# A change to a kernel

A Trainium2 kernel in Tile for eight cores. Each change is traced through the code before it is run; then its result is given, and at the end why.

## The inputs

From the reference program:

~~~python
kernel_name = 'mk_seq_postln_d1_jaxref_r8_65a276'
~~~

The reference program's inputs, by name, type and shape, before any split over the cores:

~~~text
L0_attn_hidden: bfloat16 [8, 256, 128]
L0_attn_W_in: bfloat16 [128, 1028]
L0_attn_dt_bias: bfloat16 [4]
L0_attn_A_log: bfloat16 [4]
L0_attn_norm_weight: bfloat16 [256]
L0_attn_W_out: bfloat16 [256, 128]
L0_ffn_shared_w1: bfloat16 [128, 512]
L0_ffn_shared_b1: bfloat16 [512]
L0_ffn_shared_w2: bfloat16 [512, 128]
L0_ffn_shared_b2: bfloat16 [128]
L0_ffn_router_w: bfloat16 [128, 8]
L0_ffn_router_b: bfloat16 [8]
L0_ffn_exp_w1: bfloat16 [8, 128, 512]
L0_ffn_exp_b1: bfloat16 [8, 512]
L0_ffn_exp_w2: bfloat16 [8, 512, 128]
L0_ffn_exp_b2: bfloat16 [8, 128]
~~~

## The kernel

This version passes the check below.

~~~python
import ml_dtypes
import numpy as np
from concourse import mybir
BF = mybir.dt.bfloat16
F32 = mybir.dt.float32
I32 = mybir.dt.int32
ACT = mybir.ActivationFunctionType
ALU = mybir.AluOpType
ENG = mybir.EngineType
PI = float(np.pi)
def input_shard_spec():
    return {"L0_attn_hidden": (("core_a", "core_b", "hbm"), None, None)}
def kernel(tc, ins, outs):
    nc = tc.nc
    out = outs[0]
    g = lambda n: ins[n]
    hid, W_in = g("L0_attn_hidden"), g("L0_attn_W_in")
    PE, ACTE, DVE, POOL, SP = nc.tensor, nc.scalar, nc.vector, nc.gpsimd, nc.sync
    u = np.arange(128)
    tri_np = (u[:, None] <= u[None, :]).astype(np.float32)
    mask_np = np.where(u[None, :] < u[:, None], -1e30, 0.0)
    hsel_np = (u[:, None] // 32 == np.arange(4)[None, :]).astype(np.float32)
    cb_np = np.concatenate([tri_np, np.ones((128, 128)), mask_np, hsel_np], axis=1)
    invf = (1.0 / 10000.0 ** (np.arange(32, dtype=np.float32) / 32)) / (2 * np.pi)
    cf_np = np.tile(invf, 4)[:, None].astype(np.float32).view(ml_dtypes.bfloat16)
    cb_d = nc.inline_tensor(np.concatenate([cb_np.astype(ml_dtypes.bfloat16), cf_np], axis=1), name="cb_const")
    with (
        tc.sbuf_pool(name="w", bufs=1) as wp,
        tc.sbuf_pool(name="a", bufs=1) as ap,
        tc.sbuf_pool(name="hs", bufs=4) as hsp,
        tc.psum_pool(name="ps", bufs=1) as ps,
        tc.manual_schedule(engines={ENG.Activation, ENG.DVE, ENG.PE, ENG.Pool, ENG.SP}),
    ):
        TT, TS, STT = DVE.tensor_tensor, DVE.tensor_scalar, DVE.scalar_tensor_tensor
        act, mm = ACTE.activation, PE.matmul
        def T(shape, dt, name):
            return ap.tile(shape, dt, name=name)
        def W(shape, name):
            return wp.tile(shape, BF, name=name)
        def P(shape, dt, name, tag):
            return ps.tile(shape, dt, name=name, tag=tag)
        x = W([128, 2, 128], "x")
        SP.dma_start(out=x[:], in_=hid[0].rearrange("(c p) d -> p c d", p=128))
        cb = W([128, 390], "cb")
        win = W([128, 516], "win")
        win2 = W([128, 512], "win2")
        ACTE.dma_start(out=win[:], in_=W_in[:, 512:1028])
        SP.dma_start(out=win2[:], in_=W_in[:, 0:512])
        SP.dma_start(out=cb[:], in_=cb_d[:, :])
        ACTE.preload_act_table_set("natural_log_exp_and_others")
        identb = W([128, 128], "identb")
        POOL.memset(identb[:], 1.0)
        POOL.affine_select(out=identb[:], in_=identb[:], pattern=[[-1, 128]], compare_op=ALU.is_equal, fill=0.0, base=0, channel_multiplier=1)
        dtb = W([1, 4], "dtb")
        POOL.dma_start(out=dtb[:], in_=g("L0_attn_dt_bias")[None, :])
        alog = W([128, 4], "alog")
        POOL.dma_start(out=alog[:], in_=g("L0_attn_A_log")[None, :].to_broadcast([128, 4]))
        consts = {}
        for nm, v in (("mhalf", -0.5), ("halfpi", PI / 2), ("eps6", 1e-6), ("eps5", 1e-5)):
            t = wp.tile([128, 1], F32, name=nm)
            POOL.memset(t[:], v)
            consts[nm] = t
        mhalf, halfpi, eps6, eps5 = (consts[k] for k in ("mhalf", "halfpi", "eps6", "eps5"))
        w1t = [W([128, 1, 512], "w1s"), W([128, 4, 512], "w1a"), W([128, 4, 512], "w1b")]
        wr = [W([128, 1, 512], "wrs"), W([128, 4, 512], "wra"), W([128, 4, 512], "wrb")]
        srcs = [g("L0_ffn_shared_w1")[None, :, :], g("L0_ffn_exp_w1")[0:4], g("L0_ffn_exp_w1")[4:8]]
        bsrc = [g("L0_ffn_shared_b1")[None, :], g("L0_ffn_exp_b1")[0:4], g("L0_ffn_exp_b1")[4:8]]
        w2t = [W([128, 1, 4, 128], "w2s"), W([128, 4, 4, 128], "w2a"), W([128, 4, 4, 128], "w2b")]
        w2src = [g("L0_ffn_shared_w2")[None, :, :], g("L0_ffn_exp_w2")[0:4], g("L0_ffn_exp_w2")[4:8]]
        wout = W([128, 2, 128], "wout")
        nw = W([128, 2], "nw")
        rwp = W([128, 8], "rwp")
        rwr = W([128, 8], "rwr")
        b2 = W([9, 128], "b2")
        def load_w1(k):
            n = srcs[k].shape[0]
            SP.dma_start(out=w1t[k][0:127], in_=srcs[k][:, 0:127, :].rearrange("e d f -> d e f"))
            SP.dma_start(out=wr[k][:], in_=srcs[k][:, 127, :][None, :, :].to_broadcast([128, n, 512]))
            SP.dma_start(out=w1t[k][127:128], in_=bsrc[k][None, :, :])
        load_w1(0)
        load_w1(1)
        SP.dma_start(out=wout[:], in_=g("L0_attn_W_out").rearrange("(c p) d -> p c d", p=128))
        SP.dma_start(out=nw[:], in_=g("L0_attn_norm_weight").rearrange("(c p) -> p c", p=128))
        SP.dma_start(out=rwp[0:127, :], in_=g("L0_ffn_router_w")[0:127, :])
        SP.dma_start(out=rwr[:], in_=g("L0_ffn_router_w")[127:128, :].to_broadcast([128, 8]))
        SP.dma_start(out=rwp[127:128, :], in_=g("L0_ffn_router_b")[None, :])
        SP.dma_start(out=w2t[0][:], in_=w2src[0].rearrange("e (p j) d -> p e j d", j=4))
        load_w1(2)
        for k in (1, 2):
            SP.dma_start(out=w2t[k][:], in_=w2src[k].rearrange("e (p j) d -> p e j d", j=4))
        SP.dma_start(out=b2[0:8, :], in_=g("L0_ffn_exp_b2")[:, :])
        SP.dma_start(out=b2[8:9, :], in_=g("L0_ffn_shared_b2")[None, :])
        def w1v(e):
            return w1t[0][:, 0, :] if e == 0 else w1t[1 + (e - 1) // 4][:, (e - 1) % 4, :]
        def w2v(e):
            return w2t[0][:, 0] if e == 0 else w2t[1 + (e - 1) // 4][:, (e - 1) % 4]
        def fold(e):
            k, i = (0, 0) if e == 0 else (1 + (e - 1) // 4, (e - 1) % 4)
            eng = DVE if e == 8 else POOL
            eng.tensor_tensor(out=w1t[k][0:127, i, :], in0=w1t[k][0:127, i, :], in1=wr[k][0:127, i, :], op=ALU.subtract)
        tri256, trib = cb[:, 0:256], cb[:, 0:128]
        onesb, maskb, hsel = cb[:, 128:256], cb[:, 256:384], cb[:, 384:388]
        cf = cb[:, 388:390].bitcast(F32)
        ones_row = W([1, 128], "ones_row")
        DVE.memset(ones_row[:], 1.0)
        xT = T([128, 258], BF, "xT")
        DVE.memset(xT[:, 256:258], 0.0)
        x1T = [T([128, 128], BF, f"x1T_{c}") for c in range(2)]
        for c in range(2):
            DVE.memset(x1T[c][96:128, :], 1.0)
        mvx, mx2 = [], []
        def xstats(c):
            st = T([128, 6], F32, f"stx{c}")
            DVE.bn_stats(out=st[:], in_=x[:, c, :])
            mv = T([128, 2], F32, f"mvx{c}")
            DVE.bn_aggr(out=mv[:], in_=st[:])
            m2 = T([128, 1], F32, f"mx2{c}")
            TS(out=m2[:], in0=mv[:, 0:1], scalar1=2.0, scalar2=None, op0=ALU.mult)
            mvx.append(mv)
            mx2.append(m2)
        xt_ps = P([128, 256], BF, "xt_ps", "b0")
        for c in range(2):
            PE.transpose(xt_ps[:, c * 128:(c + 1) * 128], x[:, c, :], identb[:])
        DVE.tensor_copy(out=xT[:, 0:256], in_=xt_ps[:])
        xstats(0)
        dt_ps = P([128, 2, 2, 4], F32, "dt_ps", "b1")
        for sh in range(2):
            for c in range(2):
                mm(dt_ps[:, sh, c, :], lhsT=xT[:, sh + c * 128: sh + c * 128 + 128], rhs=win[:, 512:516],
                   start=(sh == 0 and c == 0), stop=False, skip_group_check=True)
        mm(dt_ps[:], lhsT=ones_row[:], rhs=dtb[0:1, None, None, :].to_broadcast([1, 2, 2, 4]), start=False, stop=True, skip_group_check=True)
        pb = P([128, 2, 256], F32, "pb", "b3")
        pc = P([128, 2, 256], F32, "pc", "b4")
        px = P([128, 2, 256], F32, "px", "b5")
        pz = P([128, 2, 256], F32, "pz", "b6")
        for eo in range(2):
            mm(pb[:, eo, :], lhsT=win[:, eo:256:2], rhs=xT[:, 0:256], start=True, stop=True)
        for eo in range(2):
            mm(pc[:, eo, :], lhsT=win[:, 256 + eo:512:2], rhs=xT[:, 0:256], start=True, stop=True)
        for c in range(2):
            mm(pz[:, c, :], lhsT=win2[:, c * 128:(c + 1) * 128], rhs=xT[:, 0:256], start=True, stop=True)
        vm = T([128, 2, 2, 4], F32, "vm")
        TS(out=vm[:], in0=dt_ps[:], scalar1=40.0, scalar2=None, op0=ALU.min)
        ee = T([128, 2, 2, 4], F32, "ee")
        act(ee[:], vm[:], ACT.Exp)
        ll = T([128, 2, 2, 4], F32, "ll")
        act(ll[:], ee[:], ACT.Ln, bias=1.0)
        eA = T([128, 4], F32, "eA")
        act(eA[:], alog[:], ACT.Exp)
        ACTE.preload_act_table_set("silu_and_others")
        dth = T([128, 2, 4], BF, "dth")
        TT(out=dth[:], in0=dt_ps[:, 0], in1=ll[:, 0], op=ALU.max)
        dt = T([128, 2, 2, 4], F32, "dt")
        TT(out=dt[:], in0=dt_ps[:], in1=ll[:], op=ALU.max)
        dtl = T([128, 2, 4], BF, "dtl")
        TT(out=dtl[:], in0=dt[:, 0], in1=dth[:], op=ALU.subtract)
        eAb = eA[:, None, :].to_broadcast([128, 2, 4])
        dta = T([128, 2, 4], BF, "dta")
        STT(out=dta[:], in0=dt[:, 0], scalar=-1.0, in1=eAb, op0=ALU.mult, op1=ALU.mult)
        ndta = T([128, 2, 4], BF, "ndta")
        TT(out=ndta[:], in0=dt[:, 0], in1=eAb, op=ALU.mult)
        cum = [P([128, 128], F32, f"cum{c}", ["b2", "b0"][c]) for c in range(2)]
        for c in range(2):
            steps = [(t, b) for t in (dth, dtl) for b in range(c + 1)]
            for n, (t, b) in enumerate(steps):
                for h in range(4):
                    mm(cum[c][32 * h:32 * h + 32, :], lhsT=t[:, b, h:h + 1].to_broadcast([128, 32]), rhs=(trib if b == c else onesb),
                       start=(n == 0), stop=(n == len(steps) - 1), skip_group_check=True, tile_position=(0, 32 * h))
        bc = T([128, 2, 4, 128], BF, "bc")
        DVE.tensor_copy(out=bc[:, :, 0:2, :].rearrange("p c e t -> p e c t"), in_=pb[:].rearrange("p e (c t) -> p e c t", c=2))
        act(bc[:, :, 2:4, :].rearrange("p c e t -> p e c t"), pc[:].rearrange("p e (c t) -> p e c t", c=2), ACT.Copy)
        sz = T([128, 2, 256], BF, "sz")
        act(sz[:], pz[:], ACT.Silu)
        sn = [T([128, 128], BF, f"sn{c}") for c in range(2)]
        cs = [T([128, 128], BF, f"cs{c}") for c in range(2)]
        S2PI = 2 * PI * (1 - 2.0 ** -22)
        ki = [T([128, 128], I32, f"ki{c}") for c in range(2)]
        fr = [T([128, 128], F32, f"fr{c}") for c in range(2)]
        fa = [T([128, 128], F32, f"fa{c}") for c in range(2)]
        for c in range(2):
            TS(out=ki[c][:], in0=cum[c][:], scalar1=cf, scalar2=None, op0=ALU.mult)
        for c in range(2):
            STT(out=fr[c][:], in0=cum[c][:], scalar=cf, in1=ki[c][:], op0=ALU.mult, op1=ALU.subtract)
            act(sn[c][:], fr[c][:], ACT.Sin, scale=S2PI)
            STT(out=fa[c][:], in0=fr[c][:], scalar=-1.0, in1=fr[c][:], op0=ALU.mult, op1=ALU.max)
            act(cs[c][:], fa[c][:], ACT.Sin, scale=-S2PI, bias=halfpi[:, 0:1])
        ACTE.preload_act_table_set("natural_log_exp_and_others")
        for c in range(2):
            mm(px[:, c, :], lhsT=xT[:, c * 128:(c + 1) * 128], rhs=win2[:, 256:512], start=True, stop=True)
        D = T([128, 3, 4, 128], BF, "D")
        q_ps = P([128, 2, 4], F32, "q_ps", "b2")
        prod = T([128, 2, 2, 128], BF, "prod")
        def decay(k, tag):
            sb, tb = ((0, 0), (0, 1), (1, 1))[k]
            da = P([128, 4, 128], F32, f"da{k}", tag)
            steps = [(trib, ndta[:, sb, :, None].to_broadcast([128, 4, 128]))]
            if sb == tb:
                steps.append((identb[:], maskb[:, None, :].to_broadcast([128, 4, 128])))
            else:
                steps.append((onesb, dta[:, sb, :, None].to_broadcast([128, 4, 128])))
            for n, (l, r) in enumerate(steps):
                mm(da[:], lhsT=l, rhs=r, start=(n == 0), stop=False, skip_group_check=True)
            for h in range(4):
                mm(da[:, h, :], lhsT=dta[:, tb, h:h + 1].to_broadcast([128, 128]), rhs=trib, start=False, stop=(h == 3), skip_group_check=True)
            return da
        def rope_products(c):
            p1 = T([128, 4, 128], BF, f"p1_{c}")
            p2 = T([128, 4, 128], BF, f"p2_{c}")
            TT(out=p2[:], in0=bc[:, c], in1=sn[c][:, None, :].to_broadcast([128, 4, 128]), op=ALU.mult)
            TT(out=p1[:], in0=bc[:, c], in1=cs[c][:, None, :].to_broadcast([128, 4, 128]), op=ALU.mult)
            return p1, p2
        er = T([128, 2, 2, 128], BF, "er")
        orr = T([128, 2, 2, 128], BF, "orr")
        def rope_sums(c, p1, p2):
            TT(out=er[:, c], in0=p1[:, 0::2, :], in1=p2[:, 1::2, :], op=ALU.subtract)
            TT(out=orr[:, c], in0=p2[:, 0::2, :], in1=p1[:, 1::2, :], op=ALU.add)
        def qprod():
            for c in range(2):
                POOL.tensor_tensor(out=prod[:, c], in0=bc[:, c, 0:2, :], in1=bc[:, c, 2:4, :], op=ALU.mult)
            for c in range(2):
                for eo in range(2):
                    mm(q_ps[:, c, :], lhsT=prod[:, c, eo, :], rhs=hsel, start=(c == 0 and eo == 0), stop=(eo == 1), skip_group_check=True)
        whh = T([128, 2, 4], F32, "whh")
        gq = T([128, 2, 4], F32, "gq")
        xw = T([128, 2, 4, 64], BF, "xw")
        xg = T([128, 2, 4, 64], BF, "xg")
        def weigh(c, dst, wt):
            TT(out=dst[:, c], in0=px[:, c, :].rearrange("p (h q) -> p h q", h=4), in1=wt[:, c, :, None].to_broadcast([128, 4, 64]), op=ALU.mult)
        da0 = decay(0, "b7")
        fold(0)
        qprod()
        da1 = decay(1, "b0")
        POOL.tensor_tensor(out=whh[:], in0=dt[:, 0], in1=dt[:, 1], op=ALU.add)
        POOL.tensor_scalar(out=whh[:], in0=whh[:], scalar1=0.5, scalar2=None, op0=ALU.mult)
        pA = rope_products(0)
        rope_sums(0, *pA)
        STT(out=gq[:], in0=q_ps[:], scalar=-0.5, in1=dt[:, 1], op0=ALU.mult, op1=ALU.mult)
        pB = rope_products(1)
        M = T([128, 3, 4, 128], BF, "M")
        s = [P([128, 3, 128], F32, f"s{h}", ["b3", "b4", "b6", "b1"][h]) for h in range(4)]
        def scores(sb, t0, t1, col):
            for k, t in enumerate((er, orr)):
                for h in range(4):
                    rs = slice(32 * h, 32 * h + 32)
                    mm(s[h][:, col:col + t1 - t0, :], lhsT=t[rs, sb, 0, :], rhs=t[rs, t0:t1, 1, :], start=(k == 0), stop=(k == 1), skip_group_check=True, tile_position=(32 * h, 0))
        fold(1)
        scores(0, 0, 1, 0)
        weigh(0, xw, whh)
        weigh(0, xg, gq)
        act(D[:, 0], da0[:], ACT.Exp)
        act(D[:, 1], da1[:], ACT.Exp)
        yT = [P([128, 2, 128], F32, f"yT{c}", ["b7", "b5"][c]) for c in range(2)]
        def y_first(c):
            for pr in range(2):
                mm(yT[c][:, pr, :], lhsT=xg[:, c, 2 * pr:2 * pr + 2, :], rhs=identb[:], start=(pr == 0), stop=False, skip_group_check=True)
        def y_add(c, blk, sb, h, stop):
            po = slice(64 * (h % 2), 64 * (h % 2) + 64)
            mm(yT[c][po, h // 2, :], lhsT=xw[:, sb, h, :], rhs=M[:, blk, h, :], start=False, stop=stop, skip_group_check=True)
        da2 = decay(2, "b2")
        act(D[:, 2], da2[:], ACT.Exp)
        y_first(0)
        for h in range(4):
            TT(out=M[:, 0, h, :], in0=s[h][:, 0, :], in1=D[:, 0, h, :], op=ALU.mult)
        for h in range(4):
            y_add(0, 0, 0, h, True)
        nwf = wp.tile([128, 2], F32, name="nwf")
        POOL.tensor_copy(out=nwf[:], in_=nw[:])
        wo = W([128, 2, 128], "wo")
        for k in range(2):
            act(wo[:, k, :], wout[:, k, :], ACT.Copy, scale=nwf[:, k:k + 1])
        fold(2)
        MB = lambda h: TT(out=M[:, 1:3, h, :], in0=s[h][:, 1:3, :], in1=D[:, 1:3, h, :], op=ALU.mult)
        yg = [T([128, 2, 128], BF, f"yg{c}") for c in range(2)]
        sq = [T([128, 2, 128], BF, f"sq{c}") for c in range(2)]
        o_ps = [P([128, 128], F32, f"o{c}", ["b0", "b5"][c]) for c in range(2)]
        ss_ps = [P([128, 1], F32, f"ss{c}", ["b2", "b1"][c]) for c in range(2)]
        small = lambda nm: T([128, 1], F32, nm)
        r1 = [T([128, 128], F32, f"r1{c}") for c in range(2)]
        x1b = [T([128, 128], BF, f"x1b{c}") for c in range(2)]
        def gate(c):
            TT(out=yg[c][:], in0=yT[c][:], in1=sz[:, :, c * 128:(c + 1) * 128], op=ALU.mult)
        def oproj(c):
            for k in range(2):
                mm(o_ps[c][:], lhsT=yg[c][:, k, :], rhs=wo[:, k, :], start=(k == 0), stop=(k == 1))
        def sumsq(c):
            for k in range(2):
                mm(ss_ps[c][:], lhsT=sq[c][:, k, :], rhs=onesb[:, 0:1], start=(k == 0), stop=(k == 1))
        def rsqrt_act(src, scale, eps, nm):
            l, r = small("l" + nm), small("r" + nm)
            act(l[:], src, ACT.Ln, scale=scale, bias=eps[:, 0:1])
            act(r[:], l[:], ACT.Exp, scale=-0.5)
            return r
        def rsqrt_pool(src, scale, eps, nm):
            l, r = small("l" + nm), small("r" + nm)
            TS(out=l[:], in0=src, scalar1=scale, scalar2=eps, op0=ALU.mult, op1=ALU.add)
            POOL.tensor_tensor(out=r[:], in0=l[:], in1=mhalf[:], op=ALU.pow)
            return r
        def stats(src, nm):
            st, mv = T([128, 6], F32, f"st{nm}"), T([128, 2], F32, f"mv{nm}")
            DVE.bn_stats(out=st[:], in_=src)
            DVE.bn_aggr(out=mv[:], in_=st[:])
            return mv
        def norm(out_, src, mv, r):
            TS(out=out_, in0=src, scalar1=mv[:, 0:1], scalar2=r[:, 0:1], op0=ALU.subtract, op1=ALU.mult)
        def ostats(c):
            mvo = stats(o_ps[c][:], f"o{c}")
            junk = T([128, 128], BF, f"junk{c}")
            sxo = small(f"sxo{c}")
            STT(out=junk[:], in0=o_ps[c][:], scalar=2.0 / 128, in1=x[:, c, :], op0=ALU.mult, op1=ALU.mult, accum_out=sxo[:])
            nc2 = small(f"nc2{c}")
            STT(out=nc2[:], in0=mvo[:, 0:1], scalar=mx2[c][:, 0:1], in1=sxo[:], op0=ALU.mult, op1=ALU.subtract)
            return mvo, nc2
        def varsum(c, r, mvo, nc2):
            t1, var = small(f"t1{c}"), small(f"var{c}")
            STT(out=t1[:], in0=mvo[:, 1:2], scalar=r[:, 0:1], in1=nc2[:], op0=ALU.mult, op1=ALU.subtract)
            STT(out=var[:], in0=t1[:], scalar=r[:, 0:1], in1=mvx[c][:, 1:2], op0=ALU.mult, op1=ALU.add)
            return var
        def resid(c, r, mvo):
            STT(out=r1[c][:], in0=o_ps[c][:], scalar=r[:, 0:1], in1=x[:, c], op0=ALU.mult, op1=ALU.add)
            m = small(f"m1{c}")
            STT(out=m[:], in0=mvo[:, 0:1], scalar=r[:, 0:1], in1=mvx[c][:, 0:1], op0=ALU.mult, op1=ALU.add)
            return m
        fill_n = [0]
        def fill(n, tag):
            f = P([128, 512], F32, f"fill{fill_n[0]}", tag)
            fill_n[0] += 1
            for _ in range(n):
                mm(f[:], lhsT=identb[:], rhs=win2[:], start=True, stop=True)
        def tr(c, tag):
            xp = P([128, 128], BF, f"x1t{c}", tag)
            PE.transpose(xp[:], x1b[c][:], identb[:])
            DVE.tensor_copy(out=x1T[c][0:127, :], in_=xp[0:127, :])
        fill(2, "b2")
        TT(out=er[:, 1], in0=pB[0][:, 0::2, :], in1=pB[1][:, 1::2, :], op=ALU.subtract)
        gate(0)
        act(sq[0][:], yg[0][:], ACT.Square)
        TT(out=orr[:, 1], in0=pB[1][:, 0::2, :], in1=pB[0][:, 1::2, :], op=ALU.add)
        oproj(0)
        scores(0, 1, 2, 1)
        sumsq(0)
        scores(1, 1, 2, 2)
        rr = rsqrt_act(ss_ps[0][:], 1.0 / 256, eps6, "ra")
        mvo = ostats(0)
        weigh(1, xw, whh)
        var = varsum(0, rr, *mvo)
        m1 = resid(0, rr, mvo[0])
        rr = rsqrt_act(var[:], 1.0, eps5, "la")
        ACTE.preload_act_table_set("gelu_and_others")
        fill(6, "b2")
        MB(0)
        TS(out=x1b[0][:], in0=r1[0][:], scalar1=m1[:, 0:1], scalar2=rr[:, 0:1], op0=ALU.subtract, op1=ALU.mult)
        MB(1)
        tr(0, "b2")
        weigh(1, xg, gq)
        MB(2)
        MB(3)
        fold(3)
        fold(4)
        POOL.tensor_tensor(out=rwp[0:127, :], in0=rwp[0:127, :], in1=rwr[0:127, :], op=ALU.subtract)
        for e in (5, 6, 7):
            fold(e)
        acc = [T([128, 128], F32, f"acc{c}") for c in range(2)]
        every = [wp.tile([64, 8, 256], BF, name=f"every{c}") for c in range(2)]
        items = [(c, e) for c in range(2) for e in range(9)]
        hts = {}
        cbn, cbb = {}, {}
        ybank = {}
        def ffn1(i):
            c, e = items[i]
            hp = P([128, 4, 128], F32, f"h_{c}_{e}", ["b3", "b4", "b6"][i % 3])
            for j in range(4):
                mm(hp[:, j, :], lhsT=w1v(e)[:, j::4], rhs=x1T[c][:], start=True, stop=True)
            ht = hsp.tile([128, 4, 128], BF, name=f"ht_{c}_{e}", tag="ht")
            act(ht[:], hp[:], ACT.Gelu)
            hts[i] = ht
        def ffn2(i):
            c, e = items[i]
            if i == 17:
                ybank[0] = P([128, 2, 128], F32, f"y_{i}", "b5")
            elif i % 2 == 0:
                ybank[0] = P([128, 2, 128], F32, f"y_{i}", ["b7", "b2", "b1"][(i // 2) % 3])
            yp = ybank[0][:, i % 2, :]
            ht = hts.pop(i)
            for j in range(4):
                mm(yp, lhsT=ht[:, j, :], rhs=w2v(e)[:, j, :], start=(j == 0), stop=(j == 3))
            def add():
                if e == 0:
                    TT(out=acc[c][:], in0=yp, in1=x1b[c][:], op=ALU.add)
                else:
                    STT(out=acc[c][:], in0=yp, scalar=cbn[c][:, e - 1:e], in1=acc[c][:], op0=ALU.mult, op1=ALU.add)
            return add
        def router1(c):
            lg = P([128, 8], F32, f"lg{c}", "b0")
            mm(lg[:], lhsT=x1T[c][:], rhs=rwp[:], start=True, stop=True)
            mx = T([128, 8], F32, f"mx{c}")
            DVE.max(out=mx[:], in_=lg[:])
            df = T([128, 8], F32, f"df{c}")
            TS(out=df[:], in0=lg[:], scalar1=mx[:, 0:1], scalar2=None, op0=ALU.subtract)
            th = T([128, 8], F32, f"th{c}")
            act(th[:], df[:], ACT.Tanh, scale=0.5)
            return lg, mx, th
        def router2(c, lg, mx, th):
            om = T([128, 8], F32, f"om{c}")
            zz, se, dn, rc = small(f"zz{c}"), small(f"se{c}"), small(f"dn{c}"), small(f"rc{c}")
            ex = T([128, 8], F32, f"ex{c}")
            em = T([128, 8], F32, f"em{c}")
            cn = T([128, 8], F32, f"cn{c}")
            cx = T([128, 9], BF, f"cx{c}")
            cbn[c], cbb[c] = cn, cx
            POOL.memset(cx[:, 8:9], 1.0)
            TS(out=om[:], in0=th[:], scalar1=-1.0, scalar2=1.0, op0=ALU.mult, op1=ALU.add)
            yield
            DVE.reciprocal(out=om[:], in_=om[:])
            yield
            STT(out=ex[:], in0=th[:], scalar=1.0, in1=om[:], op0=ALU.add, op1=ALU.mult, accum_out=zz[:])
            yield
            STT(out=em[:], in0=lg[:], scalar=mx[:, 1:2], in1=ex[:], op0=ALU.is_ge, op1=ALU.mult, accum_out=se[:])
            yield
            STT(out=dn[:], in0=zz[:], scalar=1e-9, in1=se[:], op0=ALU.mult, op1=ALU.add)
            yield
            DVE.reciprocal(out=rc[:], in_=dn[:])
            yield
            TS(out=cn[:], in0=em[:], scalar1=rc[:, 0:1], scalar2=None, op0=ALU.mult)
            TS(out=cx[:, 0:8], in0=em[:], scalar1=rc[:, 0:1], scalar2=None, op0=ALU.mult)
            yield
        ct = [T([9, 128], BF, f"ct{c}") for c in range(2)]
        def bias2a(c):
            ctp = P([9, 128], BF, f"ctp{c}", "b0")
            PE.transpose(ctp[:], cbb[c][:], identb[:])
            DVE.tensor_copy(out=ct[c][:], in_=ctp[:])
        def bias2b(c):
            by = P([128, 128], F32, f"by{c}", "b0")
            mm(by[:], lhsT=ct[c][:], rhs=b2[:], start=True, stop=True)
            TT(out=acc[c][:], in0=by[:], in1=acc[c][:], op=ALU.add)
        mine = [T([128, 128], BF, f"mine{c}") for c in range(2)]
        def send(c):
            with tc.collective(replica_groups=[list(range(8))], shared_outs=[every[c][:]], sems=1) as col:
                (recv,) = col.sems
                col.remote_dma_broadcast_einops(every[c][:], mine[c][:], remote_sem=recv, repeat="R (a b) f -> S a R (b f)", sizes={"b": 2})
                col.wait_inc(recv, 16, acquire=[every[c][:]])
            SP.dma_start(out=out[:, c * 128:(c + 1) * 128, :].rearrange("r (a b) d -> a r (b d)", b=2), in_=every[c][:])
        adds = {}
        st = {}
        def step(i):
            if i + 2 < len(items):
                ffn1(i + 2)
            adds[i] = ffn2(i)
        ffn1(0)
        ffn1(1)
        lmt = router1(0)
        r2 = router2(0, *lmt)
        y_first(1)
        for h in range(4):
            y_add(1, 1, 0, h, False)
            y_add(1, 2, 1, h, True)
        gate(1)
        TT(out=sq[1][:], in0=yg[1][:], in1=yg[1][:], op=ALU.mult)
        step(0)
        oproj(1)
        sumsq(1)
        xstats(1)
        next(r2)
        rr = rsqrt_pool(ss_ps[1][:], 1.0 / 256, 1e-6, "rb")
        next(r2)
        mvo = ostats(1)
        next(r2)
        step(1)
        next(r2)
        next(r2)
        next(r2)
        var = varsum(1, rr, *mvo)
        next(r2)
        rr2 = rsqrt_pool(var[:], 1.0, 1e-5, "lb")
        m1 = resid(1, rr, mvo[0])
        adds[0]()
        adds[1]()
        step(2)
        TS(out=x1b[1][:], in0=r1[1][:], scalar1=m1[:, 0:1], scalar2=rr2[:, 0:1], op0=ALU.subtract, op1=ALU.mult)
        step(3)
        step(4)
        tr(1, "b5")
        fold(8)
        adds[2]()
        adds[3]()
        step(5)
        lmt = router1(1)
        r2 = router2(1, *lmt)
        adds[4]()
        next(r2)
        step(6)
        next(r2)
        adds[5]()
        next(r2)
        next(r2)
        bias2a(0)
        step(7)
        bias2b(0)
        next(r2)
        adds[6]()
        next(r2)
        adds[7]()
        next(r2)
        step(8)
        step(9)
        adds[8]()
        mv = stats(acc[0][:], "fa")
        adds[9]()
        rr = rsqrt_pool(mv[:, 1:2], 1.0, 1e-5, "fa")
        step(10)
        bias2a(1)
        step(11)
        bias2b(1)
        adds[10]()
        norm(mine[0][:], acc[0][:], mv, rr)
        send(0)
        adds[11]()
        for i in (12, 14):
            step(i)
            step(i + 1)
            adds[i]()
            adds[i + 1]()
        ACTE.preload_act_table_set("natural_log_exp_and_others")
        step(16)
        step(17)
        adds[16]()
        adds[17]()
        mv = stats(acc[1][:], "fb")
        rr = rsqrt_act(mv[:, 1:2], 1.0, eps5, "fb")
        norm(mine[1][:], acc[1][:], mv, rr)
        send(1)
~~~

## The check

Each version is built for the chip and then run in the instruction-level simulator with its race detector on. The run must end, and the outputs must be finite and agree with the reference within bounds. A version can fail by a data race, a semaphore race, a deadlock, NaN or inf, wrong values, a read of memory that it has not written, or a refusal by the build. The simulator fills memory that was never written with NaN and refuses most reads of bytes that still belong to an earlier tile. Tile gives a tile its slot at its first write; tiles of one tag take their slots in the order in which the code first writes them, while other ready work may be reordered; a deadlock over slots is found when the kernel is built.

## Change 1, to the kernel above

~~~diff
--- before.py
+++ after.py
@@ -61,43 +61,56 @@
             POOL.memset(t[:], v)
             consts[nm] = t
         mhalf, halfpi, eps6, eps5 = (consts[k] for k in ("mhalf", "halfpi", "eps6", "eps5"))
-        w1t = [W([128, 1, 512], "w1s"), W([128, 4, 512], "w1a"), W([128, 4, 512], "w1b")]
-        wr = [W([128, 1, 512], "wrs"), W([128, 4, 512], "wra"), W([128, 4, 512], "wrb")]
-        srcs = [g("L0_ffn_shared_w1")[None, :, :], g("L0_ffn_exp_w1")[0:4], g("L0_ffn_exp_w1")[4:8]]
-        bsrc = [g("L0_ffn_shared_b1")[None, :], g("L0_ffn_exp_b1")[0:4], g("L0_ffn_exp_b1")[4:8]]
+        groups = [(1, 2, 3), (4, 5), (6, 7, 8), (0,)]
+        where = {e: (k, i) for k, es in enumerate(groups) for i, e in enumerate(es)}
+        w1t = [W([128, len(es), 512], f"w1_{k}") for k, es in enumerate(groups)]
+        wr = [W([128, len(es), 512], f"wr_{k}") for k, es in enumerate(groups)]
+        w1src = [g("L0_ffn_exp_w1")[es[0] - 1:es[-1]] if es[0] else g("L0_ffn_shared_w1")[None, :, :] for es in groups]
+        b1src = [g("L0_ffn_exp_b1")[es[0] - 1:es[-1]] if es[0] else g("L0_ffn_shared_b1")[None, :] for es in groups]
         w2t = [W([128, 1, 4, 128], "w2s"), W([128, 4, 4, 128], "w2a"), W([128, 4, 4, 128], "w2b")]
         w2src = [g("L0_ffn_shared_w2")[None, :, :], g("L0_ffn_exp_w2")[0:4], g("L0_ffn_exp_w2")[4:8]]
         wout = W([128, 2, 128], "wout")
         nw = W([128, 2], "nw")
-        rwp = W([128, 8], "rwp")
-        rwr = W([128, 8], "rwr")
+        rw = W([128, 8], "rw")
+        rb = W([1, 8], "rb")
         b2 = W([9, 128], "b2")
-        def load_w1(k):
-            n = srcs[k].shape[0]
-            SP.dma_start(out=w1t[k][0:127], in_=srcs[k][:, 0:127, :].rearrange("e d f -> d e f"))
-            SP.dma_start(out=wr[k][:], in_=srcs[k][:, 127, :][None, :, :].to_broadcast([128, n, 512]))
-            SP.dma_start(out=w1t[k][127:128], in_=bsrc[k][None, :, :])
-        load_w1(0)
-        load_w1(1)
+        b1 = W([1, 3, 512], "b1")
+        def load_w1(eng, k, rows):
+            eng.dma_start(out=w1t[k][0:rows], in_=w1src[k][:, 0:rows, :].rearrange("e d f -> d e f"))
+        def load_wr(eng, k):
+            eng.dma_start(out=wr[k][:], in_=w1src[k][:, 127, :][None, :, :].to_broadcast([128, len(groups[k]), 512]))
+        def load_b1(eng, k):
+            eng.dma_start(out=w1t[k][127:128], in_=b1src[k][None, :, :])
+        def load_w2(eng, k):
+            eng.dma_start(out=w2t[k][:], in_=w2src[k].rearrange("e (p j) d -> p e j d", j=4))
         SP.dma_start(out=wout[:], in_=g("L0_attn_W_out").rearrange("(c p) d -> p c d", p=128))
         SP.dma_start(out=nw[:], in_=g("L0_attn_norm_weight").rearrange("(c p) -> p c", p=128))
-        SP.dma_start(out=rwp[0:127, :], in_=g("L0_ffn_router_w")[0:127, :])
-        SP.dma_start(out=rwr[:], in_=g("L0_ffn_router_w")[127:128, :].to_broadcast([128, 8]))
-        SP.dma_start(out=rwp[127:128, :], in_=g("L0_ffn_router_b")[None, :])
-        SP.dma_start(out=w2t[0][:], in_=w2src[0].rearrange("e (p j) d -> p e j d", j=4))
-        load_w1(2)
-        for k in (1, 2):
-            SP.dma_start(out=w2t[k][:], in_=w2src[k].rearrange("e (p j) d -> p e j d", j=4))
+        load_w1(POOL, 0, 128)
+        POOL.dma_start(out=b1[:], in_=b1src[0][None, :, :])
+        POOL.dma_start(out=rw[:], in_=g("L0_ffn_router_w")[:, :])
+        POOL.dma_start(out=rb[:], in_=g("L0_ffn_router_b")[None, :])
+        load_w1(SP, 1, 127)
+        load_wr(SP, 1)
+        load_b1(SP, 1)
+        load_w2(SP, 1)
+        load_w1(SP, 2, 127)
+        load_wr(SP, 2)
+        load_b1(SP, 2)
+        load_w2(SP, 2)
+        load_w1(SP, 3, 127)
+        load_wr(SP, 3)
+        load_b1(SP, 3)
+        load_w2(SP, 0)
         SP.dma_start(out=b2[0:8, :], in_=g("L0_ffn_exp_b2")[:, :])
         SP.dma_start(out=b2[8:9, :], in_=g("L0_ffn_shared_b2")[None, :])
+        load_wr(SP, 0)
         def w1v(e):
-            return w1t[0][:, 0, :] if e == 0 else w1t[1 + (e - 1) // 4][:, (e - 1) % 4, :]
+            return w1t[where[e][0]][:, where[e][1], :]
         def w2v(e):
             return w2t[0][:, 0] if e == 0 else w2t[1 + (e - 1) // 4][:, (e - 1) % 4]
         def fold(e):
-            k, i = (0, 0) if e == 0 else (1 + (e - 1) // 4, (e - 1) % 4)
-            eng = DVE if e == 8 else POOL
-            eng.tensor_tensor(out=w1t[k][0:127, i, :], in0=w1t[k][0:127, i, :], in1=wr[k][0:127, i, :], op=ALU.subtract)
+            k, i = where[e]
+            POOL.tensor_tensor(out=w1t[k][0:127, i, :], in0=w1t[k][0:127, i, :], in1=wr[k][0:127, i, :], op=ALU.subtract)
         tri256, trib = cb[:, 0:256], cb[:, 0:128]
         onesb, maskb, hsel = cb[:, 128:256], cb[:, 256:384], cb[:, 384:388]
         cf = cb[:, 388:390].bitcast(F32)
@@ -106,6 +119,7 @@
         xT = T([128, 258], BF, "xT")
         DVE.memset(xT[:, 256:258], 0.0)
         x1T = [T([128, 128], BF, f"x1T_{c}") for c in range(2)]
+        x1Tf = [T([128, 128], BF, f"x1Tf_{c}") for c in range(2)]
         for c in range(2):
             DVE.memset(x1T[c][96:128, :], 1.0)
         mvx, mx2 = [], []
@@ -123,6 +137,7 @@
             PE.transpose(xt_ps[:, c * 128:(c + 1) * 128], x[:, c, :], identb[:])
         DVE.tensor_copy(out=xT[:, 0:256], in_=xt_ps[:])
         xstats(0)
+        xstats(1)
         dt_ps = P([128, 2, 2, 4], F32, "dt_ps", "b1")
         for sh in range(2):
             for c in range(2):
@@ -203,17 +218,15 @@
             for h in range(4):
                 mm(da[:, h, :], lhsT=dta[:, tb, h:h + 1].to_broadcast([128, 128]), rhs=trib, start=False, stop=(h == 3), skip_group_check=True)
             return da
-        def rope_products(c):
-            p1 = T([128, 4, 128], BF, f"p1_{c}")
-            p2 = T([128, 4, 128], BF, f"p2_{c}")
-            TT(out=p2[:], in0=bc[:, c], in1=sn[c][:, None, :].to_broadcast([128, 4, 128]), op=ALU.mult)
-            TT(out=p1[:], in0=bc[:, c], in1=cs[c][:, None, :].to_broadcast([128, 4, 128]), op=ALU.mult)
-            return p1, p2
+        p1 = [T([128, 4, 128], BF, f"p1_{c}") for c in range(2)]
+        p2 = [T([128, 4, 128], BF, f"p2_{c}") for c in range(2)]
+        def rope_product(eng, c, dst, w):
+            eng.tensor_tensor(out=dst[c][:], in0=bc[:, c], in1=w[c][:, None, :].to_broadcast([128, 4, 128]), op=ALU.mult)
         er = T([128, 2, 2, 128], BF, "er")
         orr = T([128, 2, 2, 128], BF, "orr")
-        def rope_sums(c, p1, p2):
-            TT(out=er[:, c], in0=p1[:, 0::2, :], in1=p2[:, 1::2, :], op=ALU.subtract)
-            TT(out=orr[:, c], in0=p2[:, 0::2, :], in1=p1[:, 1::2, :], op=ALU.add)
+        def rope_sums(eng, c):
+            eng.tensor_tensor(out=er[:, c], in0=p1[c][:, 0::2, :], in1=p2[c][:, 1::2, :], op=ALU.subtract)
+            eng.tensor_tensor(out=orr[:, c], in0=p2[c][:, 0::2, :], in1=p1[c][:, 1::2, :], op=ALU.add)
         def qprod():
             for c in range(2):
                 POOL.tensor_tensor(out=prod[:, c], in0=bc[:, c, 0:2, :], in1=bc[:, c, 2:4, :], op=ALU.mult)
@@ -227,15 +240,19 @@
         def weigh(c, dst, wt):
             TT(out=dst[:, c], in0=px[:, c, :].rearrange("p (h q) -> p h q", h=4), in1=wt[:, c, :, None].to_broadcast([128, 4, 64]), op=ALU.mult)
         da0 = decay(0, "b7")
-        fold(0)
+        wo = W([128, 2, 128], "wo")
+        POOL.tensor_tensor(out=wo[:], in0=wout[:], in1=nw[:, :, None].to_broadcast([128, 2, 128]), op=ALU.mult)
         qprod()
         da1 = decay(1, "b0")
         POOL.tensor_tensor(out=whh[:], in0=dt[:, 0], in1=dt[:, 1], op=ALU.add)
         POOL.tensor_scalar(out=whh[:], in0=whh[:], scalar1=0.5, scalar2=None, op0=ALU.mult)
-        pA = rope_products(0)
-        rope_sums(0, *pA)
+        rope_product(DVE, 0, p2, sn)
+        rope_product(DVE, 0, p1, cs)
+        rope_product(POOL, 1, p1, cs)
+        rope_sums(DVE, 0)
         STT(out=gq[:], in0=q_ps[:], scalar=-0.5, in1=dt[:, 1], op0=ALU.mult, op1=ALU.mult)
-        pB = rope_products(1)
+        rope_product(DVE, 1, p2, sn)
+        rope_sums(POOL, 1)
         M = T([128, 3, 4, 128], BF, "M")
         s = [P([128, 3, 128], F32, f"s{h}", ["b3", "b4", "b6", "b1"][h]) for h in range(4)]
         def scores(sb, t0, t1, col):
@@ -243,7 +260,6 @@
                 for h in range(4):
                     rs = slice(32 * h, 32 * h + 32)
                     mm(s[h][:, col:col + t1 - t0, :], lhsT=t[rs, sb, 0, :], rhs=t[rs, t0:t1, 1, :], start=(k == 0), stop=(k == 1), skip_group_check=True, tile_position=(32 * h, 0))
-        fold(1)
         scores(0, 0, 1, 0)
         weigh(0, xw, whh)
         weigh(0, xg, gq)
@@ -263,12 +279,6 @@
             TT(out=M[:, 0, h, :], in0=s[h][:, 0, :], in1=D[:, 0, h, :], op=ALU.mult)
         for h in range(4):
             y_add(0, 0, 0, h, True)
-        nwf = wp.tile([128, 2], F32, name="nwf")
-        POOL.tensor_copy(out=nwf[:], in_=nw[:])
-        wo = W([128, 2, 128], "wo")
-        for k in range(2):
-            act(wo[:, k, :], wout[:, k, :], ACT.Copy, scale=nwf[:, k:k + 1])
-        fold(2)
         MB = lambda h: TT(out=M[:, 1:3, h, :], in0=s[h][:, 1:3, :], in1=D[:, 1:3, h, :], op=ALU.mult)
         yg = [T([128, 2, 128], BF, f"yg{c}") for c in range(2)]
         sq = [T([128, 2, 128], BF, f"sq{c}") for c in range(2)]
@@ -329,47 +339,54 @@
         def tr(c, tag):
             xp = P([128, 128], BF, f"x1t{c}", tag)
             PE.transpose(xp[:], x1b[c][:], identb[:])
-            DVE.tensor_copy(out=x1T[c][0:127, :], in_=xp[0:127, :])
+            DVE.tensor_copy(out=x1Tf[c][:], in_=xp[:])
+            DVE.tensor_copy(out=x1T[c][0:127, :], in_=x1Tf[c][0:127, :])
         fill(2, "b2")
-        TT(out=er[:, 1], in0=pB[0][:, 0::2, :], in1=pB[1][:, 1::2, :], op=ALU.subtract)
+        for h in range(4):
+            act(xw[:, 1, h, :], px[:, 1, 64 * h:64 * h + 64], ACT.Copy, scale=whh[:, 1, h:h + 1])
+        scores(0, 1, 2, 1)
+        scores(1, 1, 2, 2)
         gate(0)
         act(sq[0][:], yg[0][:], ACT.Square)
-        TT(out=orr[:, 1], in0=pB[1][:, 0::2, :], in1=pB[0][:, 1::2, :], op=ALU.add)
         oproj(0)
-        scores(0, 1, 2, 1)
         sumsq(0)
-        scores(1, 1, 2, 2)
+        MB(0)
         rr = rsqrt_act(ss_ps[0][:], 1.0 / 256, eps6, "ra")
         mvo = ostats(0)
-        weigh(1, xw, whh)
         var = varsum(0, rr, *mvo)
         m1 = resid(0, rr, mvo[0])
         rr = rsqrt_act(var[:], 1.0, eps5, "la")
         ACTE.preload_act_table_set("gelu_and_others")
         fill(6, "b2")
-        MB(0)
+        MB(1)
+        MB(2)
         TS(out=x1b[0][:], in0=r1[0][:], scalar1=m1[:, 0:1], scalar2=rr[:, 0:1], op0=ALU.subtract, op1=ALU.mult)
-        MB(1)
-        tr(0, "b2")
         weigh(1, xg, gq)
-        MB(2)
-        MB(3)
-        fold(3)
-        fold(4)
-        POOL.tensor_tensor(out=rwp[0:127, :], in0=rwp[0:127, :], in1=rwr[0:127, :], op=ALU.subtract)
-        for e in (5, 6, 7):
+        for e in (4, 5, 6):
             fold(e)
         acc = [T([128, 128], F32, f"acc{c}") for c in range(2)]
         every = [wp.tile([64, 8, 256], BF, name=f"every{c}") for c in range(2)]
-        items = [(c, e) for c in range(2) for e in range(9)]
-        hts = {}
+        items = [(c, e) for c in range(2) for e in (1, 2, 3, 4, 5, 6, 7, 8, 0)]
+        hts, hps = {}, {}
         cbn, cbb = {}, {}
         ybank = {}
+        def hbank(i):
+            c, e = items[i]
+            return P([128, 4, 128], F32, f"h_{c}_{e}", ["b3", "b4", "b6"][i % 3])
+        def bias1(i, hp):
+            c, e = items[i]
+            if c == 0 and e in groups[0]:
+                for j in range(4):
+                    mm(hp[:, j, :], lhsT=b1[0:1, e - 1, j::4], rhs=ones_row[:], start=(j == 0), stop=False, skip_group_check=True)
         def ffn1(i):
             c, e = items[i]
-            hp = P([128, 4, 128], F32, f"h_{c}_{e}", ["b3", "b4", "b6"][i % 3])
+            pre = i in hps
+            hp = hps[i] if pre else hbank(i)
+            plain = c == 0 and e in groups[0]
+            if not pre:
+                bias1(i, hp)
             for j in range(4):
-                mm(hp[:, j, :], lhsT=w1v(e)[:, j::4], rhs=x1T[c][:], start=True, stop=True)
+                mm(hp[:, j, :], lhsT=w1v(e)[:, j::4], rhs=(x1Tf if plain else x1T)[c][:], start=not plain, stop=True, skip_group_check=True)
             ht = hsp.tile([128, 4, 128], BF, name=f"ht_{c}_{e}", tag="ht")
             act(ht[:], hp[:], ACT.Gelu)
             hts[i] = ht
@@ -381,17 +398,23 @@
                 ybank[0] = P([128, 2, 128], F32, f"y_{i}", ["b7", "b2", "b1"][(i // 2) % 3])
             yp = ybank[0][:, i % 2, :]
             ht = hts.pop(i)
+            if e == 0:
+                mm(yp, lhsT=ct[c][:], rhs=b2[:], start=True, stop=False, skip_group_check=True)
+                mm(yp, lhsT=identb[:], rhs=x1b[c][:], start=False, stop=False, skip_group_check=True)
             for j in range(4):
-                mm(yp, lhsT=ht[:, j, :], rhs=w2v(e)[:, j, :], start=(j == 0), stop=(j == 3))
+                mm(yp, lhsT=ht[:, j, :], rhs=w2v(e)[:, j, :], start=(j == 0 and e > 0), stop=(j == 3), skip_group_check=True)
             def add():
                 if e == 0:
-                    TT(out=acc[c][:], in0=yp, in1=x1b[c][:], op=ALU.add)
+                    TT(out=acc[c][:], in0=yp, in1=acc[c][:], op=ALU.add)
+                elif e == 1:
+                    TS(out=acc[c][:], in0=yp, scalar1=cbn[c][:, 0:1], scalar2=None, op0=ALU.mult)
                 else:
                     STT(out=acc[c][:], in0=yp, scalar=cbn[c][:, e - 1:e], in1=acc[c][:], op0=ALU.mult, op1=ALU.add)
             return add
         def router1(c):
             lg = P([128, 8], F32, f"lg{c}", "b0")
-            mm(lg[:], lhsT=x1T[c][:], rhs=rwp[:], start=True, stop=True)
+            mm(lg[:], lhsT=ones_row[:], rhs=rb[:], start=True, stop=False)
+            mm(lg[:], lhsT=x1Tf[c][:], rhs=rw[:], start=False, stop=True)
             mx = T([128, 8], F32, f"mx{c}")
             DVE.max(out=mx[:], in_=lg[:])
             df = T([128, 8], F32, f"df{c}")
@@ -428,10 +451,6 @@
             ctp = P([9, 128], BF, f"ctp{c}", "b0")
             PE.transpose(ctp[:], cbb[c][:], identb[:])
             DVE.tensor_copy(out=ct[c][:], in_=ctp[:])
-        def bias2b(c):
-            by = P([128, 128], F32, f"by{c}", "b0")
-            mm(by[:], lhsT=ct[c][:], rhs=b2[:], start=True, stop=True)
-            TT(out=acc[c][:], in0=by[:], in1=acc[c][:], op=ALU.add)
         mine = [T([128, 128], BF, f"mine{c}") for c in range(2)]
         def send(c):
             with tc.collective(replica_groups=[list(range(8))], shared_outs=[every[c][:]], sems=1) as col:
@@ -445,56 +464,64 @@
             if i + 2 < len(items):
                 ffn1(i + 2)
             adds[i] = ffn2(i)
+        for i in range(3):
+            hps[i] = hbank(i)
+            bias1(i, hps[i])
+        tr(0, "b2")
+        MB(3)
+        y_first(1)
+        for h in range(4):
+            y_add(1, 1, 0, h, False)
+            y_add(1, 2, 1, h, True)
         ffn1(0)
         ffn1(1)
         lmt = router1(0)
         r2 = router2(0, *lmt)
-        y_first(1)
-        for h in range(4):
-            y_add(1, 1, 0, h, False)
-            y_add(1, 2, 1, h, True)
         gate(1)
         TT(out=sq[1][:], in0=yg[1][:], in1=yg[1][:], op=ALU.mult)
+        oproj(1)
         step(0)
-        oproj(1)
         sumsq(1)
-        xstats(1)
-        next(r2)
         rr = rsqrt_pool(ss_ps[1][:], 1.0 / 256, 1e-6, "rb")
+        fold(7)
         next(r2)
         mvo = ostats(1)
         next(r2)
         step(1)
         next(r2)
-        next(r2)
-        next(r2)
         var = varsum(1, rr, *mvo)
         next(r2)
         rr2 = rsqrt_pool(var[:], 1.0, 1e-5, "lb")
+        fold(8)
+        fold(0)
+        load_b1(SP, 0)
+        for e in (1, 2, 3):
+            fold(e)
         m1 = resid(1, rr, mvo[0])
+        next(r2)
+        next(r2)
+        next(r2)
         adds[0]()
-        adds[1]()
         step(2)
         TS(out=x1b[1][:], in0=r1[1][:], scalar1=m1[:, 0:1], scalar2=rr2[:, 0:1], op0=ALU.subtract, op1=ALU.mult)
+        adds[1]()
         step(3)
         step(4)
         tr(1, "b5")
-        fold(8)
         adds[2]()
         adds[3]()
         step(5)
+        bias2a(0)
         lmt = router1(1)
         r2 = router2(1, *lmt)
         adds[4]()
         next(r2)
+        adds[5]()
+        next(r2)
+        next(r2)
         step(6)
         next(r2)
-        adds[5]()
-        next(r2)
-        next(r2)
-        bias2a(0)
         step(7)
-        bias2b(0)
         next(r2)
         adds[6]()
         next(r2)
@@ -506,13 +533,12 @@
         mv = stats(acc[0][:], "fa")
         adds[9]()
         rr = rsqrt_pool(mv[:, 1:2], 1.0, 1e-5, "fa")
+        POOL.tensor_scalar(out=mine[0][:], in0=acc[0][:], scalar1=mv[:, 0:1], scalar2=rr[:, 0:1], op0=ALU.subtract, op1=ALU.mult)
+        send(0)
         step(10)
+        step(11)
         bias2a(1)
-        step(11)
-        bias2b(1)
         adds[10]()
-        norm(mine[0][:], acc[0][:], mv, rr)
-        send(0)
         adds[11]()
         for i in (12, 14):
             step(i)
~~~

### Trace

1. The diff, hunk by hunk.
 - Weights: `groups = [(1,2,3),(4,5),(6,7,8),(0,)]`; `w1t`/`wr` become four tiles each. `rwp`/`rwr` become `rw` [128,8] and `rb` [1,8]; `b1` [1,3,512] is new. Group 0 loads 128 rows from the Pool queue. `wr` of group 0 comes last.
 - `x1Tf` is added; `xstats(1)` moves early.
 - Rope: `p1`, `p2` become lists; chunk 1's `p1` product and both sums go to Pool. `wo` becomes one Pool multiply.
 - `tr` writes `x1Tf`, then `x1T`. `xw[:,1]` is made by four ACT copies from bank b5. `scores` and `MB` calls move.
 - FFN: expert order 1..8,0; `hbank`/`bias1` pre-open b3, b4, b6; the e=0 item adds b2's bias and `x1b` in PSUM; `bias2b` is gone.
 - Tail: y work, folds, router `next` calls, `load_b1(SP, 0)`, `bias2a` and `send(0)` move; `mine[0]` is made on Pool.

2. Slices. `es[0]-1:es[-1]` gives 0:3, 3:5, 5:8, and the shared weight for (0,). `where` gives e=5 → (1,1), e=8 → (2,2), e=0 → (3,0). `b1src[0][None,:,:]` is [1,3,512], which matches `b1`. `b1src[3]` is [1,512], so `load_b1` fills [1,1,512]. Does `w2v` still match? It keeps 1 + (e-1)//4, and the `w2t` shapes are unchanged; all three are loaded. Closed.

3. Group 0 is used in two forms. For c=0, `plain` takes `x1Tf` against all 128 raw rows plus `b1`. For c=1 it takes folded rows 0:127 and row 127 as bias against `x1T`, whose row 127 stays 1.0 from `DVE.memset(x1T[c][96:128, :], 1.0)`. Could the fold or `load_b1(SP, 0)` come before the raw reads? Items 0, 1, 2 are e=1, 2, 3: `ffn1(0)`, `ffn1(1)`, and `ffn1(2)` inside `step(0)`. `fold(1..3)` and `load_b1(SP, 0)` are written after `step(1)`, so they are WAR-ordered by Tile's tracked accesses. The first c=1 use is item 9, in `step(7)`, after them. Closed.

4. Other folds: e=4 is needed by `ffn1(3)` in `step(1)` and 4, 5, 6 are folded before; e=7 by `ffn1(6)` in `step(4)`, after `fold(7)`; e=8 in `step(5)` and e=0 in `step(6)`, after `fold(8)`, `fold(0)`. Each tile has its `wr` loaded. Every expert is folded once.

5. PSUM flags in the pre-opened banks. `bias1` issues j=0 with start, j=1..3 without. The Trainium skill's PSUM page says a `first_mm` clears bits over the whole 2 KiB bank in the quadrants written, and a later matmul overwrites clear bits. M=128 covers all four quadrants, so j=1..3 overwrite. `ffn1` then uses `start=not plain` = False and accumulates. Does another matmul start in b3, b4 or b6 in between? `tr(0)` uses b2, `y_first(1)`/`y_add` b5, the router b0. None does. For i ≥ 3, `hps` has no entry, `bias1` does nothing, and start is True per column block, each complete before the next.

6. e=0 accumulation. Item 8 takes column 0 of bank b2: start on the `ct` matmul, then identity × `x1b`, then four w2 matmuls without start. Item 9 starts column 1 only after these on the in-order PE, clearing bits but not data. Item 17 has its own b5 tile. `ct[c]` is [9,128] and `b2` is [9,128], with `cx[:, 8:9]` = 1 supplying the shared bias. The sum is the old `by` + `x1b` + FFN.

7. `acc` initialization: `adds[0]` and `adds[9]` are e=1 and write with `TS`; the next seven accumulate; `adds[8]` and `adds[17]` add e=0 just before `stats`. No read precedes a write.

8. Generator count. Seven yields are in `router2`. For c=0: after `fold(7)` 1, after `ostats` 2, after `step(1)` 3, after `varsum` 4, after `resid` 5, 6, 7. `adds[0]` follows the seventh, so `cn` exists. For c=1: 1 after `adds[4]`, 2 and 3 after `adds[5]`, 4 after `step(6)`, 5 after `step(7)`, 6 after `adds[6]`, 7 after `adds[7]`. `adds[9]` and `bias2a(1)` are later. No StopIteration.

9. Slots. b0: xt_ps, cum1, da1, o0, lg0, ctp0, lg1, ctp1. ctp0 now precedes lg1; lg0's last reader is the fourth `next`, long before `bias2a(0)`, and ctp0 is copied before lg1 is first written. b3/b4/b6: items 0..2 need s0..s2 released by `MB(0)`, `MB(1)`, `MB(2)`, all written before `hbank`. Might PE stall there while DVE needs later PE work? DVE work up to `MB(2)` needs scores, `oproj(0)`, `sumsq(0)`, all earlier on PE. No cycle.

10. b1: s3 is read by `MB(3)`, written before ss1. b5: px readers (weigh, ACT copies) precede `y_first(1)`; then yT1 is read by `gate(1)`, o1, x1t1 and y_17. b2: da2, fill0, ss0, fill1, x1t0, then y_2. b7: y_6 needs `adds[0]`, `adds[1]`, both before `step(6)`. y_8 needs `adds[2]`, `adds[3]`; y_10 needs 4, 5; y_16 needs 10, 11. All are earlier. `ht` has four slots and at most three are live.

11. Engine legality. The operands of Pool's new instructions, `wout`, `nw`, `wo`, `bc`, `cs`, `p1`, `p2`, `er`, `orr`, `acc`, `mv`, `rr` and `mine` among them, are all SBUF, so the rule that GpSimd cannot touch PSUM holds. ACT reads px with `scale=whh[:, 1, h:h+1]`, an fp32 [128,1] scalar. The DVE reads of px share that bank; Tile serializes same-bank pairs of two engines within a tensor.

12. Rope on Pool: `er[:,1]` = p1 even − p2 odd, `orr[:,1]` = p2 even + p1 odd, as before. Does PE's earlier `scores(0,1,2,1)` wait on something behind it? Pool needs `p2[1]` from DVE, which needs only `bc` and `sn`; the DVE `gq` before it needs `q_ps`, earlier on PE. `wo` waits on two SP loads queued without waits. `oproj(0)` has `wo`. Closed.

13. `xw[:,1]`, `M[:,1:3]` and `xg[:,1]` are all written before `y_first(1)` and `y_add`. `xstats(1)` appends in order 0, 1. Router: the K=1 `rb` matmul starts, `rw` with `x1Tf` adds; both operands are written.

14. `send(0)` now precedes `step(10)`. Pool has no compute after it that PE needs: c=1's `cx` memset and all folds are earlier, and the last rsqrt is on ACT. SP's `load_b1` is also ahead of the output DMA. Leftover names (`rwp`, `pB`, `bias2b`, `nwf`) have no remaining use.

15. Nothing broken was found. The riskiest access is the overwrite of row 127 of `w1_0` by `load_b1(SP, 0)` while raw readers exist; `step(0)`, containing `ffn1(2)`, stands before it and closes that. The remaining doubt is builder acceptance of the open PSUM groups and Pool scalar operands. The forecast is a pass.

Verdict before the run: it passes the check (chance of passing: 85 in 100).

### Result

The version passed the check.

## Why change 1 passed

A near version deadlocked:

~~~text
concourse.bass_interp.DeadlockException: Deadlock detected!
Tile ctp0_655 (needed by I-656, InstMatmult from kernel.py::420) is waiting for a slot of tag 'b0' of pool 'ps' (bufs=1); all of that tag's slots are held by lg1_632.
If the tiles on a line above must be live at the same time, raise bufs= for their tag or give some of them another tag.
Core 0, ins I-657, InstTensorCopy from kernel.py::421 deadlocked waiting for instruction I-656, InstMatmult from kernel.py::420 to complete in instruction I-657
Core 0, ins I-658, InstTensorScalarPtr from kernel.py::406 deadlocked waiting for instruction I-657, InstTensorCopy from kernel.py::421 to start in instruction I-658
[cut]
~~~

From that version to this one (the hunks that bear on the fault; 9 others are left out):

~~~diff
--- before.py
+++ after.py
@@ -465,4 +512,5 @@
         adds[3]()
         step(5)
+        bias2a(0)
         lmt = router1(1)
         r2 = router2(1, *lmt)
@@ -471,5 +519,4 @@
         adds[5]()
         next(r2)
-        bias2a(0)
         next(r2)
         step(6)
~~~

The weak place is PSUM tag `b0`, which has one slot (`bufs=1`). `lg0`, `ctp0`, `lg1` and `ctp1` pass through it in written order. `lg` stays live until the fourth yield of `router2`, where `STT(out=em[:], in0=lg[:], ...)` reads it for the last time.

In this version `bias2a(0)` stands after `step(5)` and before `lmt = router1(1)`. All seven `next(r2)` calls of chunk 0 have run by then, so `lg0` is free and `cbb[0]` is complete. `ctp0` is copied to `ct[0]`, then `lg1` takes the slot, and `bias2a(1)` comes after chunk 1's seventh yield.

The near version called `bias2a(0)` after only two yields of chunk 1. The message says `ctp0_655` waits for the slot held by `lg1_632`, and that the copy I-657 waits for the transpose I-656. I-658, likely the third-yield `STT` into `ex`, waits behind that copy on DVE. The `em` read that would free `lg1` is written later still, so the cycle closes. The message states the slot rule; the written order supplies the cycle.

The kernel before change 1 also took `lg1` first, but called `bias2a(0)` after the fourth `next(r2)`, past the last `lg` read.

On a chip. No chip run of this version is shown, and a pass in the simulator leaves that open.

The trace in hindsight. The forecast was right. Step 9 decided it: it lists b0 as "lg0, ctp0, lg1, ctp1" and notes that `ctp0` now precedes `lg1`. Step 8 supplies the yield counts, seven for each chunk, and these recount correctly. Step 15 named the `load_b1(SP, 0)` overwrite as the riskiest access; that is also ordered, but the near version shows the tighter margin was the b0 order. The pass settles the doubt left in step 15 about "open PSUM groups and Pool scalar operands" for the build and the simulator.

To carry over. When a change moves a tile's first write among others sharing a one-slot PSUM tag, find the last read of the slot's current holder, generator yields included. Check that no instruction ahead of that read on its in-order engine waits for the new tile.
